# A change to a kernel

A Trainium2 kernel in raw Bass. Each change is traced through the code before it is run; then its result is given, and at the end why.

## The inputs

From the reference program:

~~~python
kernel_name = 'mk_prb_d4_jaxref_r8_f64f32'
~~~

The reference program's inputs, by name, type and shape:

~~~text
L0_attn_x: float32 [8, 512, 128]
L0_attn_Wqkv: float32 [128, 384]
L0_attn_Wproj: float32 [128, 128]
L0_attn_bproj: float32 [128]
L0_attn_q_scale: float32 [8]
L0_attn_k_scale: float32 [8]
L0_ffn_gate_w: float32 [10, 128]
L0_ffn_gate_b: float32 [10]
L0_ffn_expert_w: float32 [8, 128, 128]
L0_ffn_expert_b: float32 [8, 128]
L1_attn_Wq: float32 [64, 128]
L1_attn_bq: float32 [64]
L1_attn_Wk: float32 [64, 128]
L1_attn_bk: float32 [64]
L1_attn_Wv: float32 [64, 128]
L1_attn_bv: float32 [64]
L1_attn_decay: float32 [64]
L1_attn_Wo: float32 [128, 64]
L1_attn_bo: float32 [128]
L1_ffn_gate_w: float32 [8, 128]
L1_ffn_w1: float32 [8, 128, 128]
L1_ffn_w2: float32 [8, 128, 128]
L2_attn_Wq: float32 [512, 128]
L2_attn_Wk: float32 [512, 128]
L2_attn_Wv: float32 [1024, 128]
L2_ffn_w1_w: float32 [512, 128]
L2_ffn_w1_s: float32 [512]
L2_ffn_w2_w: float32 [512, 128]
L2_ffn_w2_s: float32 [512]
L2_ffn_h1_w: float32 [512, 512]
L2_ffn_h1_s: float32 [512]
L2_ffn_h2_w: float32 [512, 512]
L2_ffn_h2_s: float32 [512]
L2_ffn_w3_w: float32 [128, 512]
L2_ffn_w3_s: float32 [128]
L3_attn_xw: float32 [128]
L3_attn_rW: float32 [128, 128]
L3_attn_kW: float32 [128, 128]
L3_attn_vW: float32 [128, 128]
L3_attn_gW: float32 [128, 128]
L3_attn_r_la: float32 [64, 128]
L3_attn_r_lb: float32 [128, 64]
L3_attn_r_ll: float32 [128]
L3_attn_k_la: float32 [64, 128]
L3_attn_k_lb: float32 [128, 64]
L3_attn_k_ll: float32 [128]
L3_attn_v_la: float32 [64, 128]
L3_attn_v_lb: float32 [128, 64]
L3_attn_v_ll: float32 [128]
L3_attn_g_la: float32 [64, 128]
L3_attn_g_lb: float32 [128, 64]
L3_attn_g_ll: float32 [128]
L3_attn_d_la: float32 [64, 128]
L3_attn_d_lb: float32 [128, 64]
L3_attn_d_ll: float32 [128]
L3_attn_ln_w: float32 [8]
L3_attn_ln_b: float32 [8]
L3_attn_oW: float32 [128, 128]
L3_attn_init_state: float32 [16, 8, 8]
L3_attn_u: float32 [128]
L3_ffn_W1: float32 [512, 128]
L3_ffn_b1: float32 [512]
L3_ffn_W2: float32 [128, 512]
L3_ffn_b2: float32 [128]
~~~

## The kernel

This version passes the check below. Parts that the changes do not touch are left out, as marked.

~~~python
from contextlib import ExitStack
import numpy as np
import concourse.bass as bass
from concourse import mybir
F32 = mybir.dt.float32
BF16 = mybir.dt.bfloat16
ALU = mybir.AluOpType
ACT = mybir.ActivationFunctionType
AX_X = mybir.AxisListType.X
B, T, D = 8, 512, 128
NTOK = B * T
P = 128
# ... lines 13 to 16 left out
E0, E0_TRUE = 10, 8
# ... lines 18 to 70 left out
def packed(v):
# ... lines 72 to 75 left out
    first = {
# ... lines 77 to 82 left out
        "expert0": f["L0_ffn_expert_w"].transpose(1, 0, 2).reshape(P, -1),
# ... lines 84 to 136 left out
def single(a):
    return a.bitcast(mybir.dt.float32r)
def at(b, n=T):
    return bass.ts(b, n)
# ... lines 141 to 150 left out
def layer_norm(nc, ctx, sh, xc, ps, x_loaded=None):
    mean_done, centred, squared, var_done, rstd_done, normed = (
        ctx.enter_context(nc.semaphore(n))
        for n in ("mean_done", "centred", "squared", "var_done", "rstd_done", "normed"))
    x, xn, w = sh["x"], sh["xn"], sh["common"]
# ... lines 156 to 165 left out
    def tensor(pe):
        def mean(b):
            nc.tensor.matmul(ps[:, b, :], w["mean_all"], x[:, at(b)], start=True, stop=True).then_inc(mean_done, 1)
        def variance(b):
            pe.wait_ge(squared, b + 1)
            nc.tensor.matmul(ps[:, b, :], w["mean_all"], xn[:, at(b)], start=True, stop=True).then_inc(var_done, 1)
# ... lines 172 to 178 left out
    def vector(dve):
        def centre(b):
            dve.wait_ge(mean_done, b + 1)
            nc.vector.tensor_tensor(xc[:, at(b)], x[:, at(b)], ps[:, b, :], ALU.subtract).then_inc(centred, 1)
        def scale(b):
            dve.wait_ge(rstd_done, b + 1)
            nc.vector.tensor_tensor(xn[:, at(b)], xc[:, at(b)], xn[:, at(b)], ALU.mult).then_inc(normed, 1)
        ahead(dve, 4, centre, scale)
    def scalar(act):
        def square(b):
            act.wait_ge(centred, b + 1)
            nc.scalar.activation(xn[:, at(b)], xc[:, at(b)], ACT.Square).then_inc(squared, 1)
        def rstd(b):
            act.wait_ge(var_done, b + 1)
            nc.scalar.activation(xn[:, at(b)], ps[:, b, :], ACT.Ln, bias=sh["eps"][:, 0:1])
            act.drain()
            nc.scalar.activation(xn[:, at(b)], xn[:, at(b)], ACT.Exp, scale=-0.5).then_inc(rstd_done, 1)
# ... lines 196 to 198 left out
def gate_logits(nc, pe, xn, gate, ps, n, normed, done):
    for t in range(NT):
        if t % NBLK == 0:
            pe.wait_ge(normed, t // NBLK + 1)
        last = nc.tensor.matmul(ps[:, 0, t * n:(t + 1) * n], xn[:, t * P:(t + 1) * P], gate,
# ... lines 204 to 207 left out
def probabilities(nc, dve, lg, stat, exped_in, exped, n):
    nc.vector.reduce_max(stat[:, 0:NT], lg[:, :, :], AX_X)
    dve.drain()
    nc.vector.tensor_tensor(lg[:, :, :], lg[:, :, :], over(stat[:, 0:NT], n), ALU.subtract).then_inc(exped_in, 1)
    dve.wait_ge(exped, 1)
    nc.vector.reduce_sum(stat[:, 0:NT], lg[:, :, :], AX_X)
    dve.drain()
    nc.vector.reciprocal(stat[:, NT:2 * NT], stat[:, 0:NT])
    dve.drain()
    nc.vector.tensor_tensor(lg[:, :, :], lg[:, :, :], over(stat[:, NT:2 * NT], n), ALU.mult)
    dve.drain()
def precedence(nc, dve, p, first, n):
    for e in range(n):
        for others, before in ((slice(0, e), ALU.is_ge), (slice(e, n), ALU.is_gt)):
            count = others.stop - others.start
            if count:
                nc.vector.tensor_tensor(first[:, :, e, others], p[:, :, others], over(p[:, :, e], count), before)
    dve.drain()
def layer0_norm(nc, sh):
    x, xn, w = sh["x"], sh["xn"], sh["w"][0]
    with ExitStack() as ctx:
        xc = ctx.enter_context(nc.sbuf_tensor("n0_xc", [P, NTOK], F32))
        ps = ctx.enter_context(nc.psum_tensor("n0_ps", [P, 8, 512], F32))
        logits_done = ctx.enter_context(nc.semaphore("logits_done"))
        ln_pe, ln_dve, ln_act, normed = layer_norm(nc, ctx, sh, xc, ps, sh["x_loaded"])
        block = ctx.enter_context(nc.Block())
        @block.sync
        def _(sp):
            sp.dma_start(sh["common"].tensor[:, :], sh["common_dram"]).then_inc(sh["common_loaded"], 16)
            for half in range(2):
                cols = slice(half * NTOK // 2, (half + 1) * NTOK // 2)
                sp.dma_start(x[:, cols], sh["x_dram"][:, cols]).then_inc(sh["x_loaded"][half], 16)
            sp.dma_start(w.tensor[:, :], sh["w_dram"][0]).then_inc(sh["w_loaded"][0], 16)
        @block.tensor
        def _(pe):
            ln_pe(pe)
            pe.wait_ge(sh["w_loaded"][0], 16)
            gate_logits(nc, pe, xn, w["gate0"], ps, E0, normed, logits_done)
        @block.scalar
        def _(act):
            nc.scalar.preload_act_table_set("natural_log_exp_and_others")
            ln_act(act)
        @block.vector
        def _(dve):
            nc.vector.memset(sh["eps"][:, 0:1], EPS).then_inc(sh["eps_set"], 1)
            nc.vector.memset(sh["eps"][:, 1:2], 1.0).then_inc(sh["eps_set"], 1)
            ln_dve(dve)
            dve.wait_ge(logits_done, 1)
            nc.vector.tensor_tensor(sh["logits0"][:, :, :], ps[:, 0, 0:NT * E0].rearrange("p (t e) -> p t e", e=E0),
                                    w["gate0_b"].unsqueeze(1).broadcast_to([P, NT, E0]), ALU.add)
SETS = H0
LAG = 2
BOUND0 = float(HD0)
RING0 = 3
def ring_order0():
    order = [("qk", 0), ("v", 0), ("ms", 0), ("rep", 0, 0), ("rep", 0, 1)]
    for b in range(B):
        for s in range(SETS):
            order += [("s", b, s, 0), ("s", b, s, 1)]
            if s in (0, 1):
                order.append(("rep", b, 2 + s))
            if s == 2 and b + 1 < B:
                order.append(("qk", b + 1))
            if s == 3 and b > 0:
                order.append(("nd", b - 1))
            if s == 5 and b + 1 < B:
                order.append(("v", b + 1))
            if s == 7 and b + 1 < B:
                order.append(("ms", b + 1))
            if s in (14, 15) and b + 1 < B:
                order.append(("rep", b + 1, s - 14))
    return order + [("nd", B - 1)]
def layer0_mix(nc, sh):
    x, xn, w = sh["x"], sh["xn"], sh["w"][0]
    turn_of = {use: n for n, use in enumerate(ring_order0())}
    with ExitStack() as ctx:
        sb = lambda name, shape, dt=F32: ctx.enter_context(nc.sbuf_tensor(name, shape, dt))
        sem = lambda name: ctx.enter_context(nc.semaphore(name))
        stacks = {"q": [sb(f"q_stack{i}", [P, 4, T]) for i in range(2)],
                  "k": [sb(f"k_stack{i}", [P, 4, T]) for i in range(2)]}
        sel = sb("sel", [P, 4, P])
        v = [sb(f"v{i}", [P, NBLK, H0, 32]) for i in range(2)]
        probs = [sb(f"probs0_{i}", [P, 4, T]) for i in range(3)]
        qk, sq, inv = sb("qk", [P, 2, T]), sb("sq", [P, 2, T]), sb("inv", [P, 2, T])
        high, low = sb("qk_high", [P, 2, T]), sb("qk_low", [P, 2, T])
        o_sb = sb("o_sb", [P, 4, T])
# ... lines 294 to 300 stand in the diff
        bound = sb("bound", [P, 12])
        ps_ring = ctx.enter_context(nc.psum_tensor("ps_ring0", [P, RING0, 2, 512], F32))
        ps_o = ctx.enter_context(nc.psum_tensor("ps_o", [P, 512], F32))
        ps_y = ctx.enter_context(nc.psum_tensor("ps_y", [P, 512], F32))
        ring_done = [sem(f"ring0_done{i}") for i in range(RING0)]
        ring_read = [sem(f"ring0_read{i}") for i in range(RING0)]
        padded = sem("padded")
        sel_ready = sem("sel_ready")
        bound_ready = sem("bound_ready")
        squared, inv_ready = sem("squared"), sem("inv_ready")
        scaled = sem("scaled")
        split_ready = sem("split_ready")
# ... lines 313 to 318 stand in the diff
            sem(n) for n in ("exp_in", "exp_out", "combined", "turned", "cw_rows_ready", "cw_stored"))
        block = ctx.enter_context(nc.Block())
        def empty(eng, use):
            n = turn_of[use]
            if n >= RING0:
                eng.wait_ge(ring_read[n % RING0], n // RING0)
            return ps_ring[:, n % RING0, :, :], ring_done[n % RING0]
        def filled(eng, use):
            n = turn_of[use]
            eng.wait_ge(ring_done[n % RING0], n // RING0 + 1)
            return ps_ring[:, n % RING0, :, :], ring_read[n % RING0]
        def was_read(eng, use):
            n = turn_of[use]
            eng.wait_ge(ring_read[n % RING0], n // RING0 + 1)
        @block.sync
        def _(sp):
            sp.wait_ge(cw_ready, 1)
            to = sh["cw_dram"].rearrange("e (k t p) -> k t e p", k=2, p=P)
            for k in range(2):
                sp.dma_start(to[k], cw_rows[:, k, :]).then_inc(cw_stored, 16)
            sp.wait_ge(cw_stored, 32)
            for b in range(B):
                if b:
                    sp.wait_ge(xe_ready, b * E0_TRUE)
                    sp.wait_ge(biased, b)
                here = sh["cw_dram"][:, at(b)]
                sp.dma_start(cwb[:, :, :], here.unsqueeze(0).broadcast_to([P, E0_TRUE, T])).then_inc(cw_loaded, 16)
                sp.dma_start(cwT[:, :], here).then_inc(cw_loaded, 16)
        @block.gpsimd
        def _(pool):
# ... lines 349 to 357 stand in the diff
            def rms(b, step):
                if step == 0:
                    ps, read = filled(act, ("ms", b))
                    if b:
                        act.wait_ge(scaled, b)
                    nc.scalar.activation(inv[:, :, :], ps, ACT.Ln, bias=bound[:, 8:9]).then_inc(read, 1)
                elif step == 1:
                    nc.scalar.activation(inv[:, :, :], inv[:, :, :], ACT.Exp, scale=0.5)
                elif step == 2:
                    nc.scalar.activation(inv[:, :, :], inv[:, :, :], ACT.Ln, bias=bound[:, 9:10])
                else:
                    nc.scalar.activation(inv[:, :, :], inv[:, :, :], ACT.Exp, scale=-1.0).then_inc(inv_ready, 1)
                act.drain()
            act.wait_ge(exp_in, 1)
            nc.scalar.activation(lg[:, :, :], lg[:, :, :], ACT.Exp).then_inc(exp_out, 1)
            act.wait_ge(bound_ready, 1)
            for step in range(4):
                rms(0, step)
            for b in range(B):
                for s in range(SETS):
                    n = b * SETS + s
                    if n >= 3:
                        act.wait_ge(pv_done, n - 2)
                    for half in range(2):
                        ps, read = filled(act, ("s", b, s, half))
                        nc.scalar.activation(probs[n % 3][:, 2 * half:2 * half + 2, :], ps, ACT.Exp,
                                             scale=float(HD0) ** -0.5).then_inc(read, 1)
                    if b + 1 < B and 7 <= s < 11:
                        rms(b + 1, s - 7)
# ... lines 387 to 392 stand in the diff
            dve.drain()
            nc.vector.reduce_max(bound[:, 8:9], bound[:, 0:8], AX_X)
            dve.drain()
            nc.vector.tensor_scalar(bound[:, 11:12], w["shift_row"], bound[:, 8:9], -BOUND0, ALU.mult, ALU.mult)
            nc.vector.tensor_copy(bound[:, 10:11], w["shift_row"])
            dve.drain()
            nc.vector.memset(bound[:, 8:9], 2.0 ** -63)
            nc.vector.memset(bound[:, 9:10], 1e-8).then_inc(bound_ready, 1)
            def take_qk(b):
                ps, read = filled(dve, ("qk", b))
                nc.vector.tensor_copy(qk[:, :, :], ps).then_inc(read, 1)
            def take_v(b):
                ps, read = filled(dve, ("v", b))
                if b > 1:
                    dve.wait_ge(pv_done, (b - 1) * SETS)
                nc.vector.tensor_copy(v[b % 2][:, :, :, 0:8], ps[:, 0, :].rearrange("p (m h c) -> p m h c", m=NBLK, c=8)
                                      ).then_inc(read, 1)
            def scale_qk(b):
                dve.wait_ge(inv_ready, b + 1)
                for n, scale in enumerate(("qs_col", "ks_col")):
                    last = nc.vector.scalar_tensor_tensor(qk[:, n, :], qk[:, n, :], w[scale], inv[:, n, :], ALU.mult, ALU.mult)
                last.then_inc(scaled, 1)
                dve.drain()
                nc.vector.tensor_copy(single(high[:, :, :]), qk[:, :, :])
                dve.drain()
                nc.vector.tensor_tensor(single(low[:, :, :]), qk[:, :, :], high[:, :, :], ALU.subtract).then_inc(split_ready, 1)
            def take_rep(b, i):
                name, n = ("q", "k")[i % 2], i // 2
                ps, read = filled(dve, ("rep", b, i))
                nc.vector.tensor_scalar(single(stacks[name][b % 2][:, 2 * n:2 * n + 2, :]), ps,
                                        bound[:, 10 + i % 2:11 + i % 2], None, ALU.add).then_inc(read, 1)
            def copy_o(b, g):
                dve.wait_ge(pv_done, b * SETS + 4 * g + 4)
                if b:
                    filled(dve, ("nd", b - 1))
                nc.vector.tensor_copy(o_sb[:, g, :], ps_o[:, :]).then_inc(o_copied, 1)
            def weigh(b, e):
                n = b * E0_TRUE + e
                if e == 0:
# ... lines 432 to 438 stand in the diff
                dve.drain()
            def divide(b, half):
                part = slice(half * T // 2, (half + 1) * T // 2)
                nc.vector.reciprocal(rden[:, part], nd[:, 1, part])
                dve.drain()
                if b:
                    dve.wait_ge(y_done, b)
                nc.vector.tensor_tensor(on[:, part], nd[:, 0, part], rden[:, part], ALU.mult).then_inc(on_ready, 1)
            def add(b):
                dve.wait_ge(y_done, b + 1)
                nc.vector.scalar_tensor_tensor(x[:, at(b)], ps_y[:, :], w["bproj0"], x[:, at(b)],
                                               ALU.add, ALU.add).then_inc(x_added, 1)
            def route_start():
                nc.vector.reduce_max(stat[:, 0:NT], lg[:, :, :], AX_X)
                dve.drain()
                nc.vector.tensor_tensor(lg[:, :, :], lg[:, :, :], over(stat[:, 0:NT], E0), ALU.subtract).then_inc(exp_in, 1)
            def route_probs():
                dve.wait_ge(exp_out, 1)
                nc.vector.reduce_sum(stat[:, 0:NT], lg[:, :, :], AX_X)
                dve.drain()
                nc.vector.reciprocal(stat[:, NT:2 * NT], stat[:, 0:NT])
                dve.drain()
                nc.vector.tensor_tensor(lg[:, :, :], lg[:, :, :], over(stat[:, NT:2 * NT], E0), ALU.mult)
                dve.drain()
            def route():
                precedence(nc, dve, lg, first, E0)
                nc.vector.reduce_sum(rank[:, :, :], first[:, :, :, :], AX_X)
                dve.drain()
                nc.vector.tensor_scalar(rank[:, :, :], rank[:, :, :], 1.5, None, ALU.is_lt)
                dve.drain()
                nc.vector.tensor_tensor(cw[:, :, :], lg[:, :, 0:E0_TRUE], rank[:, :, 0:E0_TRUE], ALU.mult)
                dve.drain()
                nc.vector.reduce_sum(stat[:, 0:NT], cw[:, :, :], AX_X)
                dve.drain()
                nc.vector.tensor_scalar(stat[:, NT:2 * NT], stat[:, 0:NT], 0.0, None, ALU.is_le)
                dve.drain()
                nc.vector.tensor_tensor(stat[:, 0:NT], stat[:, 0:NT], stat[:, NT:2 * NT], ALU.add)
                dve.drain()
                nc.vector.reciprocal(stat[:, 2 * NT:3 * NT], stat[:, 0:NT])
                dve.drain()
                nc.vector.tensor_tensor(cw[:, :, :], cw[:, :, :], over(stat[:, 2 * NT:3 * NT], E0_TRUE),
                                        ALU.mult).then_inc(combined, 1)
            route_start()
            take_qk(0)
            take_v(0)
            route_probs()
            scale_qk(0)
            take_rep(0, 0)
            take_rep(0, 1)
            for b in range(B):
                follows = b + 1 < B
                take_rep(b, 2)
                take_rep(b, 3)
                if follows:
                    take_qk(b + 1)
                if b == 0:
                    route()
                    dve.wait_ge(turned, 1)
                    nc.vector.tensor_copy(cw_rows[:, :, :], ps_y[:, 0:2 * P].rearrange("p (k c) -> p k c", k=2)).then_inc(cw_ready, 1)
                if b:
                    copy_o(b - 1, 3)
                    take_nd(b - 1)
                    divide(b - 1, 0)
                    divide(b - 1, 1)
                copy_o(b, 0)
                if follows:
                    take_v(b + 1)
                if b:
                    weigh(b, 0)
                    weigh(b, 1)
                    add(b - 1)
                    weigh(b, 2)
                    copy_o(b, 1)
                    weigh(b, 3)
                    weigh(b, 4)
                    weigh(b, 5)
                else:
                    copy_o(b, 1)
                    weigh(b, 0)
                    weigh(b, 1)
                    weigh(b, 2)
                if follows:
                    scale_qk(b + 1)
                if b == 0:
                    weigh(b, 3)
                copy_o(b, 2)
                for e in range(6 if b else 4, E0_TRUE):
                    weigh(b, e)
                if follows:
                    take_rep(b + 1, 0)
                    take_rep(b + 1, 1)
            copy_o(B - 1, 3)
            take_nd(B - 1)
            divide(B - 1, 0)
            divide(B - 1, 1)
            add(B - 1)
        @block.tensor
        def _(pe):
            def project(b, n):
                ps, done = empty(pe, ("qk", b))
                if b == 0 and n == 0:
                    pe.wait_ge(sh["w_loaded"][0], 16)
                last = nc.tensor.matmul(ps[:, n, :], w["wq0" if n == 0 else "wk0"], xn[:, at(b)], start=True, stop=True)
                if n == 1:
                    last.then_inc(done, 1)
            def project_v(b):
                ps, done = empty(pe, ("v", b))
                for m in range(NBLK):
                    last = nc.tensor.matmul(ps[:, 0, m * P:(m + 1) * P], xn[:, b * T + m * P:b * T + (m + 1) * P], w["wv0"],
                                            start=True, stop=True)
                last.then_inc(done, 1)
            def mean_square(b, n):
                ps, done = empty(pe, ("ms", b))
                pe.wait_ge(squared, b + 1)
                last = nc.tensor.matmul(ps[:, n, :], sh["common"]["mean_head"], sq[:, n, :], start=True, stop=True)
                if n == 1:
                    last.then_inc(done, 1)
            def replicate(b, i):
                n, pair = i % 2, i // 2
                ps, done = empty(pe, ("rep", b, i))
                pe.wait_ge(split_ready, b + 1)
                for part, of in enumerate((high, low)):
                    for k in range(2):
                        rows = slice(32 * (2 * pair + k), 32 * (2 * pair + k) + 32)
                        last = nc.tensor.matmul(ps[:, k, :], single(sel[rows, 2 * n + part, :]), single(of[rows, n, :]),
                                                start=(part == 0), stop=(part == 1))
                last.then_inc(done, 1)
            def scores(b, s, half):
                g, m = s // 4, s % 4
                ps, done = empty(pe, ("s", b, s, half))
                if half == 0 and m == 0 and g in (0, 2):
                    was_read(pe, ("rep", b, g))
                    was_read(pe, ("rep", b, g + 1))
                for k in range(2):
                    rows = slice(32 * (2 * half + k), 32 * (2 * half + k) + 32)
                    last = nc.tensor.matmul(ps[:, k, :], single(stacks["k"][b % 2][rows, g, m * P:(m + 1) * P]),
                                            single(stacks["q"][b % 2][rows, g, :]), start=True, stop=True)
                last.then_inc(done, 1)
            def times_v(n):
                b, s = n // SETS, n % SETS
                g, m = s // 4, s % 4
                was_read(pe, ("s", b, s, 0))
                was_read(pe, ("s", b, s, 1))
                if m == 0:
                    was_read(pe, ("v", b))
                    if n:
                        pe.wait_ge(o_copied, b * 4 + g)
                for j in range(4):
                    last = nc.tensor.matmul(ps_o[32 * j:32 * j + 32, :], v[b % 2][:, m, 4 * g + j, :], probs[n % 3][:, j, :],
                                            start=(m == 0), stop=(m == NBLK - 1))
                last.then_inc(pv_done, 1)
            def place(b, n):
                ps, done = empty(pe, ("nd", b))
                pe.wait_ge(o_copied, b * 4 + 4)
                for g in range(4):
                    last = nc.tensor.matmul(ps[32 * g:32 * g + 32, n, :], w["place"][:, n * 32:n * 32 + 32], o_sb[:, g, :],
                                            start=True, stop=True)
                if n == 1:
                    last.then_inc(done, 1)
            def expert(b, e):
# ... lines 599 to 607 stand in the diff
            def output(b):
                pe.wait_ge(on_ready, 2 * b + 2)
                nc.tensor.matmul(ps_y[:, :], w["wproj0"], on[:, :], start=False, stop=True).then_inc(y_done, 1)
            def turn_cw():
                pe.wait_ge(combined, 1)
                for k in range(2):
                    last = nc.tensor.transpose(ps_y[:, k * P:(k + 1) * P],
                                               cw[:, :, :].rearrange("p (k t) e -> p k (t e)", k=2)[:, k, :],
                                               sh["common"]["ident"])
                last.then_inc(turned, 1)
            project(0, 0)
            project(0, 1)
            project_v(0)
            mean_square(0, 0)
            mean_square(0, 1)
            pe.wait_ge(sel_ready, 1)
            pe.wait_ge(padded, 4)
            replicate(0, 0)
            replicate(0, 1)
            for b in range(B):
                follows = b + 1 < B
                for s in range(SETS):
                    scores(b, s, 0)
                    scores(b, s, 1)
                    if s in (0, 1):
                        replicate(b, 2 + s)
                    if s == 3 and b == 0:
                        turn_cw()
                    if b and s == 3:
                        place(b - 1, 0)
                        place(b - 1, 1)
                    if b and s == 6:
                        output(b - 1)
                    if follows:
                        if s == 2:
                            project(b + 1, 0)
                            project(b + 1, 1)
                        if s == 5:
                            project_v(b + 1)
                        if s == 7:
                            mean_square(b + 1, 0)
                            mean_square(b + 1, 1)
                        if s in (14, 15):
                            replicate(b + 1, s - 14)
                    if b:
                        if s >= 8:
                            expert(b, s - 8)
                    elif s >= 12:
                        if s == 12:
                            pe.wait_ge(cw_ready, 1)
                        expert(b, 2 * (s - 12))
                        expert(b, 2 * (s - 12) + 1)
                    if s == 15:
                        expert_bias(b)
                    n = b * SETS + s - LAG
                    if n >= 0:
                        times_v(n)
            for n in range(B * SETS - LAG, B * SETS):
                times_v(n)
            place(B - 1, 0)
            place(B - 1, 1)
            output(B - 1)
WAYS1 = 8
HS1 = 8
LEAD1 = 6
FIRST1 = [0, 2]
FIRST_PIECE = 4
STEPS1 = 9
BANK_LOGITS, BANK_COUNT, BANK_QV, BANK_K, BANK_KT, BANK_VT, BANK_A, BANK_S = range(8)
BANK_O, BANK_TURN = BANK_LOGITS, BANK_COUNT
def layer1_route_and_attend(nc, sh):
    x, xn, w = sh["x"], sh["xn"], sh["w"][1]
    with ExitStack() as ctx:
        sb = lambda name, shape, dt=F32: ctx.enter_context(nc.sbuf_tensor(name, shape, dt))
        sem = lambda name: ctx.enter_context(nc.semaphore(name))
        xc = sh["attended1"][:, :, :].rearrange("p b t -> p (b t)")
        pr = sb("n1_prob", [P, NT, E1])
        first = sb("n1_first", [P, NT, E1, E1])
        tie = xc[:, NTOK // 2:].rearrange("p (t e f) -> p t e f", e=E1, f=E1)
        rank = sb("n1_rank", [P, NT, E1])
# ... lines 688 to 723 left out
        def piece(b):
            n = sh["w"][2].width // (B + 1 - FIRST_PIECE)
            return slice((b - FIRST_PIECE) * n, (b - FIRST_PIECE + 1) * n)
# ... lines 727 to 735 left out
        def _(pe):
            def project(b):
                if b:
                    pe.wait_ge(qk_read, 2 * b)
                nc.tensor.matmul(ps[:, BANK_QV, :], w["wqv1"], xn[:, at(b)], start=True, stop=True).then_inc(qk_done, 1)
                nc.tensor.matmul(ps[0:DS, BANK_K, :], w["wk1"], xn[:, at(b)], start=True, stop=True).then_inc(qk_done, 1)
            def turn_kv(b):
# ... lines 743 to 745 left out
                for m in range(NBLK):
                    tokens = slice(m * P, (m + 1) * P)
# ... lines 748 to 752 left out
            def within(b):
                if b:
                    pe.wait_ge(a_read, b)
                for m in range(NBLK):
                    tokens = slice(m * P, (m + 1) * P)
# ... lines 758 to 800 left out
            gate_logits(nc, pe, xn, w["gate1"], ps, E1, normed, logits_done)
# ... lines 802 to 820 left out
        def _(act):
            copy = lambda to, of: nc.scalar.activation(to, of, ACT.Copy)
# ... lines 823 to 846 left out
            for b in range(B + 1):
# ... lines 848 to 873 left out
                if b >= FIRST_PIECE:
                    nc.scalar.activation(single(sh["w2_high"].tensor[:, piece(b)]), sh["w"][2].tensor[:, piece(b)], ACT.Copy
                                         ).then_inc(high_ready, 1)
        @block.gpsimd
        def _(pool):
# ... lines 879 to 888 left out
            for b in range(B + 1):
# ... lines 890 to 912 left out
                if b >= FIRST_PIECE:
                    pool.wait_ge(high_ready, b - FIRST_PIECE + 1)
                    last = nc.gpsimd.tensor_tensor(single(sh["w2_low"].tensor[:, piece(b)]), sh["w"][2].tensor[:, piece(b)],
                                                   sh["w2_high"].tensor[:, piece(b)], ALU.subtract)
# ... lines 917 to 920 left out
        def _(dve):
# ... lines 922 to 937 left out
            nc.vector.tensor_tensor(rank[:, :, :], pr[:, :, :], rank[:, :, :], ALU.subtract)
# ... lines 939 to 941 left out
            nc.vector.tensor_scalar(mass[:, :, :], mass[:, :, :], 1.0, 1e9, ALU.subtract, ALU.mult)
# ... lines 943 to 982 left out
def layer1_experts(nc, sh):
    x, xn, w = sh["x"], sh["xn"], sh["w"][1]
    with ExitStack() as ctx:
        sb = lambda name, shape, dt=F32: ctx.enter_context(nc.sbuf_tensor(name, shape, dt))
        sem = lambda name: ctx.enter_context(nc.semaphore(name))
# ... lines 988 to 991 left out
        ps_y = ctx.enter_context(nc.psum_tensor("ps_y1", [P, 2, 512], F32))
# ... lines 993 to 998 left out
        def _(sp):
            sp.wait_ge(sh["scores_stored"], 16)
            for e, end in zip(FIRST1, FIRST1[1:] + [E1]):
                sp.dma_start(score[0][:, e:end, :], sh["score_dram"][e:end, at(0)].unsqueeze(0).broadcast_to([P, end - e, T])
                             ).then_inc(first_loaded[e], 16)
            for b in range(1, B):
                if b > 1:
                    sp.wait_ge(hs_ready, (b - 1) * E1)
                sp.dma_start(score[b % 2][:, :, :], sh["score_dram"][:, at(b)].unsqueeze(0).broadcast_to([P, E1, T])
# ... lines 1008 to 1016 left out
        def _(dve):
# ... lines 1018 to 1028 left out
            def add(b):
                dve.wait_ge(down_done, (b + 1) * E1)
                nc.vector.scalar_tensor_tensor(x[:, at(b)], ps_y[:, b % 2, :], w["bo1"], x[:, at(b)], ALU.add, ALU.add
                                               ).then_inc(x_added, 1)
            for b in range(B):
                nc.vector.tensor_tensor(x[:, at(b)], x[:, at(b)], xn[:, at(b)], ALU.add)
# ... lines 1035 to 1042 left out
        def _(pe):
            def up(n):
# ... lines 1045 to 1047 left out
                nc.tensor.matmul(ps_h[:, n % 4, :], w["up1"][:, e * F1:(e + 1) * F1], xn[:, at(b)], start=True, stop=True).then_inc(up_done, 1)
            def down(n):
                b, e = n // E1, n % E1
                pe.wait_ge(hs_ready, n + 1)
                nc.tensor.matmul(ps_y[:, b % 2, :], w["down1"][:, e * P:(e + 1) * P], hs[:, n % 3, :],
                                 start=False, stop=(e == E1 - 1)).then_inc(down_done, 1)
            def unproject(b):
                if b > 1:
                    pe.wait_ge(x_added, b - 1)
                nc.tensor.matmul(ps_y[:, b % 2, :], w["wo1"], sh["attended1"][:, b, :], start=True, stop=False)
# ... lines 1058 to 1120 left out
def split_products(nc, out, a, b, start=True, stop=True):
    terms = ((a[1], b[0]), (a[0], b[1]), (a[0], b[0]))
    for n, (lhsT, rhs) in enumerate(terms):
        last = nc.tensor.matmul(out, single(lhsT), single(rhs), start=(start and n == 0), stop=(stop and n == 2))
    return last
def layer2_mix(nc, sh):
# ... lines 1127 to 1130 left out
    with ExitStack() as ctx:
        sb = lambda name, shape, dt=F32: ctx.enter_context(nc.sbuf_tensor(name, shape, dt))
        sem = lambda name: ctx.enter_context(nc.semaphore(name))
# ... lines 1134 to 1197 left out
        def _(pool):
# ... lines 1199 to 1201 left out
            for b in range(B):
                pool.wait_ge(xh_ready, b + 1)
                nc.gpsimd.tensor_tensor(single(xl[:, :]), xb[:, :], xh[:, :], ALU.subtract).then_inc(xl_ready, 1)
                for t in range(FT):
                    pool.wait_ge(gate_high_ready, b * FT + t + 1)
                    nc.gpsimd.tensor_tensor(single(gate_low[:, t, :]), raw[:, t % 2, :], gate_high[:, t, :], ALU.subtract
                                            ).then_inc(gate_low_ready, 1)
        @block.scalar
        def _(act):
# ... lines 1211 to 1218 left out
            def take_high(b, name, i):
                ps, _ = filled(act, (name, b, i))
                nc.scalar.activation(single(high[name][:, 2 * i:2 * i + 2, :]), ps, ACT.Copy).then_inc(high_ready, 1)
# ... lines 1222 to 1268 left out
        def _(dve):
            def centre(b):
                ps, read = filled(dve, ("mean", b))
                nc.vector.tensor_tensor(xc[:, :], x[:, at(b)], ps[:, 0, :], ALU.subtract).then_inc(read, 1)
                dve.drain()
                dve.sem_inc(squared, 1)
            def normed(b):
# ... lines 1276 to 1281 left out
                nc.vector.tensor_copy(single(xh[:, :]), xb[:, :]).then_inc(xh_ready, 1)
            def take_low(b, name, i):
# ... lines 1284 to 1286 left out
                nc.vector.tensor_tensor(single(low[name][:, 2 * i:2 * i + 2, :]), ps, high[name][:, 2 * i:2 * i + 2, :],
                                        ALU.subtract).then_inc(read, 1)
            def take_gate(b, t):
# ... lines 1290 to 1300 left out
                nc.vector.tensor_copy(single(gate_high[:, t, :]), raw[:, t % 2, :]).then_inc(gate_high_ready, 1)
# ... lines 1302 to 1307 left out
            def take_rows(b, p):
# ... lines 1309 to 1312 left out
                nc.vector.tensor_copy(single(rows[:, n % 2, :]), ps[0:2 * NBLK, 0, 0:P]).then_inc(read, 1)
# ... lines 1314 to 1327 left out
            def add_attention(b):
                ps, read = top_filled(dve, ("att", b))
                nc.vector.tensor_tensor(x[:, at(b)], x[:, at(b)], ps[:, 0, :], ALU.add).then_inc(read, 1)
            def add_hidden(b):
                ps, read = filled(dve, ("y", b))
                nc.vector.scalar_tensor_tensor(x[:, at(b)], ps[:, 0, :], w["s3_2"], x[:, at(b)], ALU.mult, ALU.add).then_inc(read, 1)
            nc.vector.tensor_scalar(half_s1[:, :], w["s1_2"], 0.5, None, ALU.mult)
            nc.vector.tensor_copy(single(ones_row[:, :]), w["ones_row2"]).then_inc(ones_ready, 1)
# ... lines 1336 to 1366 left out
        def _(pe):
            def weight(name, first, n=P):
                return wh[name][:, first:first + n], wl[name][:, first:first + n]
            def average(b, name, of):
# ... lines 1371 to 1373 left out
                nc.tensor.matmul(ps[:, 0, :], mean_all, of, start=True, stop=True).then_inc(done, 1)
            def project(b, name, i):
                ps, done = empty(pe, (name, b, i))
                for j in range(2):
                    last = split_products(nc, ps[:, j, :], weight(f"w{name}2", (2 * i + j) * P), (xh[:, :], xl[:, :]))
                last.then_inc(done, 1)
            def gates(b, t):
                ps, done = empty(pe, ("gate", b, t))
                for j, name in enumerate(("w1_2", "w2_2")):
                    last = split_products(nc, ps[:, j, :], weight(name, t * P), (xh[:, :], xl[:, :]))
                last.then_inc(done, 1)
            def values(b, m):
                ps, done = empty(pe, ("v", b, m))
                tokens = slice(m * P, (m + 1) * P)
                for j in range(2):
                    last = split_products(nc, ps[:, j, :], (xh[:, tokens], xl[:, tokens]), weight("wv2", j * T, T))
                last.then_inc(done, 1)
            def hide1(b, i, between):
                ps, done = empty(pe, ("h1", b, i))
                for j in range(2):
                    t = 2 * i + j
                    for kt in range(FT):
                        if i == 0 and j == 0:
                            pe.wait_ge(gate_low_ready, b * FT + kt + 1)
                        last = split_products(nc, ps[:, j, :], weight("h1_2", kt * T + t * P),
# ... lines 1399 to 1424 left out
            def head_rows(j):
                return slice(64 * j, 64 * j + 64)
            def maxima(b, p, m):
# ... lines 1428 to 1431 left out
                for j in range(2):
                    last = nc.tensor.matmul(ps[:, j, :], single(high["q"][head_rows(j), p, m * P:(m + 1) * P]),
                                            single(high["k"][head_rows(j), p, :]), start=True, stop=True)
# ... lines 1435 to 1444 left out
            def scores(b, p, m):
# ... lines 1446 to 1449 left out
                keys = slice(m * P, (m + 1) * P)
                for i, (lhsT, rhs) in enumerate(((low["k"], high["q"]), (high["k"], low["q"]), (high["k"], high["q"]))):
                    for j in range(2):
                        nc.tensor.matmul(ps[:, j, :], single(lhsT[head_rows(j), p, keys]), single(rhs[head_rows(j), p, :]),
                                         start=(i == 0), stop=False)
                for j in range(2):
                    last = nc.tensor.matmul(ps[:, j, :], single(ones_row[head_rows(j), :]), single(sh_row[n % 2][head_rows(j), :]),
                                            start=False, stop=True)
                last.then_inc(done, 1)
            def times_v(b, p, s):
# ... lines 1460 to 1470 left out
                for k in range(2):
                    queries = slice((2 * i + k) * P, (2 * i + k + 1) * P)
# ... lines 1473 to 1482 left out
            average(0, "mean", x[:, at(0)])
# ... lines 1484 to 1486 left out
            for b in range(B):
# ... lines 1488 to 1508 left out
                if b + 1 < B:
                    average(b + 1, "mean", x[:, at(b + 1)])
# ... lines 1511 to 1536 left out
        self.before = 0 if b is None else len(STARTS)
# ... lines 1538 to 1543 left out
def layer3_mix(nc, sh):
    x, xn, w = sh["x"], sh["xn"], sh["w"][4]
    mean_all, mean_head = sh["common"]["mean_all"], sh["common"]["mean_head"]
    with ExitStack() as ctx:
        sb = lambda name, shape, dt=F32: ctx.enter_context(nc.sbuf_tensor(name, shape, dt))
        sem = lambda name: ctx.enter_context(nc.semaphore(name))
# ... lines 1550 to 1571 left out
        ps_y = ctx.enter_context(nc.psum_tensor("ps_y3", [P, 512], F32))
# ... lines 1573 to 1597 left out
        def ternary_weight(nc_engine, eng, n):
# ... lines 1599 to 1602 left out
            nc_engine.tensor_tensor(tern[n][:, :], tern[n][:, :], mag[n][:, :], ALU.subtract)
            eng.drain()
            nc_engine.tensor_tensor(tern[n][:, :], tern[n][:, :], m, ALU.subtract)
# ... lines 1606 to 1615 left out
        def _(pool):
# ... lines 1617 to 1619 left out
            nc.gpsimd.tensor_tensor(single(vw_low[:, :]), vw, vw_high[:, :], ALU.subtract).then_inc(vw_ready, 1)
            pool.drain()
            def turn_program(turn):
                a, b = turn.a, turn.b
                if a is not None:
                    pool.wait_ge(xv_ready, a)
                    nc.gpsimd.tensor_tensor(dx[:, 1:T], xn[:, bass.ds(a * T, T - 1)], xn[:, bass.ds(a * T + 1, T - 1)], ALU.subtract)
                    pool.drain()
                    nc.gpsimd.tensor_tensor(dx[:, 0:1], zero[:, :], xn[:, bass.ds(a * T, 1)], ALU.subtract).then_inc(dx_ready, 1)
# ... lines 1629 to 1689 left out
        def _(dve):
            dve.wait_ge(sh["w_loaded"][4], 16)
            nc.vector.tensor_copy(single(vw_high[:, :]), vw).then_inc(vw_high_ready, 1)
# ... lines 1693 to 1697 left out
            nc.vector.tensor_scalar(bound[:, 0:2], ps_y[:, 0:2], 1.0 / FF, 1e-8, ALU.mult, ALU.max)
# ... lines 1699 to 1704 left out
            def turn_program(turn):
# ... lines 1706 to 1724 left out
                if a is not None:
                    dve.wait_ge(dx_ready, a + 1)
                    nc.vector.scalar_tensor_tensor(lerp[:, :], dx[:, :], w["xw"], xn[:, at(a)], ALU.mult, ALU.add).then_inc(lerp_ready, 1)
# ... lines 1728 to 1740 left out
                if a is not None:
                    dve.drain()
                    nc.vector.tensor_tensor(xv[:, :], xv[:, :], xn[:, at(a)], ALU.add)
                    dve.drain()
                    nc.vector.tensor_copy(single(xv_high[:, :]), xv[:, :])
                    dve.drain()
                    nc.vector.tensor_tensor(single(xv_low[:, :]), xv[:, :], xv_high[:, :], ALU.subtract).then_inc(xv_ready, 1)
                if b is not None:
# ... lines 1749 to 1752 left out
                    nc.vector.tensor_tensor(y[:, :], y[:, :], ps_y[:, :], ALU.add).then_inc(y_ready, 1)
                    dve.wait_ge(y_mean, b + 1)
                    nc.vector.tensor_tensor(yc[:, :], y[:, :], ps_y[:, :], ALU.subtract).then_inc(centred, 1)
# ... lines 1756 to 1766 left out
                if b is not None:
                    dve.wait_ge(out_done, b + 1)
                    nc.vector.scalar_tensor_tensor(x[:, at(b)], ps_x[:, :], w["b2_3"], x[:, at(b)], ALU.add, ALU.add).then_inc(x_added, 1)
# ... lines 1770 to 1773 left out
        def _(pe):
            pe.sem_inc(picked, 3)
            pe.wait_ge(summed3, 2)
            nc.tensor.matmul(ps_y[:, 0:2], mean_all, row_sum[:, :], start=True, stop=True).then_inc(scaled, 1)
# ... lines 1778 to 1782 left out
            def turn_program(turn):
                a, b = turn.a, turn.b
                def v_product(name, part):
                    bank = turn.bank(name)
                    pe.wait_ge(ring_read[bank], turn.earlier(name))
                    cols = slice(part * P, (part + 1) * P)
                    split_products(nc, ps_r[:, bank, :], (vw_high[:, cols], vw_low[:, cols]),
# ... lines 1790 to 1803 left out
                def pick(j):
# ... lines 1805 to 1809 left out
                    nc.tensor.matmul(ps_y[:, :], w["pick_j"][:, j * P:(j + 1) * P], rs[:, j % 4, :],
                                     start=(j == 0), stop=(j == HD3 - 1)).then_inc(picked, 1)
                def lora(name, of, tanh_of):
# ... lines 1813 to 1815 left out
                    product(name, (f"lb_{of}", th[tanh_of[3:]][:, :]))
                def written(of):
                    pe.wait_ge(ring_read[turn.bank(of)], turn.earlier(of) + 1)
                def up(t):
# ... lines 1820 to 1822 left out
                    nc.tensor.matmul(ps_f[:, t % 2, :], w["W1_3"][:, t * P:(t + 1) * P], xn[:, at(b)], start=True, stop=True).then_inc(up_done, 1)
# ... lines 1824 to 1846 left out
                if a is not None:
                    written("lb_d")
                    product("la_dd", ("la_d", xn[:, at(a)]), ("la_d", dmix["d"][:, :]))
# ... lines 1850 to 1866 left out
                if a is not None:
                    for n in "rk":
                        written(f"lb_{n}")
                        product(n, (f"{n}W", xn[:, at(a)]), (f"{n}W", dmix[n][:, :]))
                if b is not None:
                    pe.wait_ge(y_ready, b + 1)
                    nc.tensor.matmul(ps_y[:, :], mean_head, y[:, :], start=True, stop=True).then_inc(y_mean, 1)
# ... lines 1874 to 1878 left out
                if a is not None:
                    written("lb_g")
                    product("g", ("gW", xn[:, at(a)]), ("gW", dmix["g"][:, :]))
# ... lines 1882 to 1890 left out
def program(nc, x_dram, packs_dram, packs_width, out):
    with ExitStack() as top:
        sem = lambda name: top.enter_context(nc.semaphore(name))
        sb = lambda ctx, name, shape: ctx.enter_context(nc.sbuf_tensor(name, shape, F32))
        sh = {
            "x": sb(top, "x", [P, NTOK]), "xn": sb(top, "xn", [P, NTOK]), "eps": sb(top, "eps", [P, 2]),
            "x_dram": x_dram, "common_dram": packs_dram[0], "w_dram": packs_dram[1:], "w": {},
            "out": out,
            "cw_dram": nc.dram_tensor("combine_by_expert", (E0_TRUE, NTOK), F32, kind="Internal").ap(),
# ... lines 1900 to 1954 left out
~~~

## The check

Each version is built for the chip and then run in the instruction-level simulator with its race detector on. The run must end, and the outputs must be finite and agree with the reference within bounds. A version can fail by a data race, a semaphore race, a deadlock, NaN or inf, wrong values, a read of memory that it has not written, or a refusal by the build. The simulator fills memory that was never written with NaN and refuses most reads of bytes that still belong to an earlier tile.

## Change 1, to the kernel above

~~~diff
--- before.py
+++ after.py
@@ -294,7 +294,9 @@
         nd, rden, on = sb("nd", [P, 2, T]), sb("rden", [P, T]), sb("on", [P, T])
         cwb = sb("cwb", [P, E0_TRUE, T])
         cwT = sb("cwT", [E0_TRUE, T])
-        xe = sb("xe", [P, 3, T])
+        xe, xe_high, xe_low = (sb(n, [P, 3, T]) for n in ("xe", "xe_high", "xe_low"))
+        wide = E0_TRUE * P
+        expert_high, expert_low = sb("expert0_high", [P, wide]), sb("expert0_low", [P, wide])
         lg, rank = sh["logits0"], sb("rank0", [P, NT, E0])
         first = cwb[:, :, :].rearrange("p e t -> p (e t)")[:, 0:NT * E0 * E0].rearrange("p (t e f) -> p t e f", t=NT, e=E0)
         stat, cw, cw_rows = sb("stat0", [P, 3 * NT]), sb("cw0", [P, NT, E0_TRUE]), sb("cw_rows0", [P, 2, P])
@@ -313,6 +315,7 @@
         pv_done = sem("pv_done")
         o_copied, on_ready = sem("o_copied"), sem("on_ready")
         xe_ready, xe_used = sem("xe_ready"), sem("xe_used")
+        xe_low_ready, expert_high_ready, expert_ready = sem("xe_low_ready"), sem("expert_high_ready"), sem("expert_ready")
         y_done, x_added = sem("y_done"), sem("x_added")
         cw_loaded, biased = sem("cw_loaded"), sem("biased")
         exp_in, exp_out, combined, turned, cw_ready, cw_stored = (
@@ -349,9 +352,19 @@
             for i in range(2):
                 nc.gpsimd.memset(v[i][:, :, :, 9:32], 0.0).then_inc(padded, 1)
                 nc.gpsimd.memset(v[i][:, :, :, 8:9], 1.0).then_inc(padded, 1)
+            pool.wait_ge(expert_high_ready, 1)
+            nc.gpsimd.tensor_tensor(single(expert_low[:, :]), w["expert0"], expert_high[:, :], ALU.subtract).then_inc(expert_ready, 1)
+            def rest(b):
+                for n in range(b * E0_TRUE, (b + 1) * E0_TRUE):
+                    pool.wait_ge(xe_ready, n + 1)
+                    nc.gpsimd.tensor_tensor(single(xe_low[:, n % 3, :]), xe[:, n % 3, :], xe_high[:, n % 3, :], ALU.subtract
+                                            ).then_inc(xe_low_ready, 1)
             for b in range(B):
                 was_read(pool, ("qk", b))
                 nc.gpsimd.tensor_tensor(sq[:, :, :], qk[:, :, :], qk[:, :, :], ALU.mult).then_inc(squared, 1)
+                if b:
+                    rest(b - 1)
+            rest(B - 1)
         @block.scalar
         def _(act):
             nc.scalar.preload_act_table_set("natural_log_exp_and_others")
@@ -387,6 +400,7 @@
         @block.vector
         def _(dve):
             nc.vector.tensor_tensor(bound[:, 0:8], w["qs_row"], w["ks_row"], ALU.mult)
+            nc.vector.tensor_copy(single(expert_high[:, :]), w["expert0"]).then_inc(expert_high_ready, 1)
             nc.vector.tensor_copy(single(sel[:, :, :]), w["select"].rearrange("p (s c) -> p s c", c=P)).then_inc(sel_ready, 1)
             dve.drain()
             nc.vector.scalar_tensor_tensor(bound[:, 0:8], bound[:, 0:8], -1.0, bound[:, 0:8], ALU.mult, ALU.max)
@@ -432,7 +446,10 @@
                     dve.wait_ge(cw_loaded, b * 32 + 32)
                 if n >= 3:
                     dve.wait_ge(xe_used, n - 2)
-                nc.vector.tensor_tensor(xe[:, n % 3, :], xn[:, at(b)], cwb[:, e, :], ALU.mult).then_inc(xe_ready, 1)
+                    dve.wait_ge(xe_low_ready, n - 2)
+                nc.vector.tensor_tensor(xe[:, n % 3, :], xn[:, at(b)], cwb[:, e, :], ALU.mult)
+                dve.drain()
+                nc.vector.tensor_copy(single(xe_high[:, n % 3, :]), xe[:, n % 3, :]).then_inc(xe_ready, 1)
             def take_nd(b):
                 ps, read = filled(dve, ("nd", b))
                 nc.vector.tensor_copy(nd[:, :, :], ps).then_inc(read, 1)
@@ -599,9 +616,12 @@
                 if e == 0 and b:
                     pe.wait_ge(x_added, b)
                 n = b * E0_TRUE + e
-                pe.wait_ge(xe_ready, n + 1)
-                nc.tensor.matmul(ps_y[:, :], w["expert0"][:, e * P:(e + 1) * P], xe[:, n % 3, :],
-                                 start=(e == 0), stop=False).then_inc(xe_used, 1)
+                pe.wait_ge(xe_low_ready, n + 1)
+                if n == 0:
+                    pe.wait_ge(expert_ready, 1)
+                of = slice(e * P, (e + 1) * P)
+                split_products(nc, ps_y[:, :], (expert_high[:, of], expert_low[:, of]), (xe_high[:, n % 3, :], xe_low[:, n % 3, :]),
+                               e == 0, False).then_inc(xe_used, 1)
             def expert_bias(b):
                 pe.wait_ge(cw_loaded, b * 32 + 32)
                 nc.tensor.matmul(ps_y[:, :], w["expert0_b"][0:E0_TRUE, :], cwT[:, :], start=False, stop=False).then_inc(biased, 1)
~~~

### Trace

1. The hunks, in order.
   - Hunk 1 adds SBUF tensors `xe_high`, `xe_low` ([P, 3, T]) and `expert_high`, `expert_low` ([P, 1024]).
   - Hunk 2 adds semaphores `xe_low_ready`, `expert_high_ready`, `expert_ready`.
   - Hunk 3 adds Pool work: `expert_low`, then `rest(b)`, which writes `xe_low` slot n % 3.
   - Hunk 4 adds a DVE copy of `w["expert0"]` into `expert_high`.
   - Hunk 5 makes `weigh` also wait on `xe_low_ready`, drain, and copy `xe` to `xe_high`; `xe_ready` moves to that copy.
   - Hunk 6 turns the expert matmul into three float32r products into `ps_y`, waiting on `xe_low_ready` instead of `xe_ready`.

2. Space. Growth is 2 × 6144 + 2 × 4096 = 20480 bytes per partition. The mix's older tensors are:
   - stacks 32768, `sel` 2048, `v` 16384, `probs` 24576
   - `qk`/`sq`/`inv` 12288, `high`/`low` 8192, `o_sb` 8192, `nd`/`rden`/`on` 8192
   - `cwb` 16384, `cwT` 2048, `xe` 6144, and about 3760 for `rank`, `stat`, `cw`, `cw_rows`, `bound`.

   That is about 140976, and 161456 with the growth. `x` and `xn` add 32768 and `logits0` 1280, giving 195504. Pack 0, from the names used here, is near 2260 columns, about 9040 bytes, and the common matrices 1536. The sum is near 206100. The Trainium skill's SBUF page gives about 208 KiB usable, so roughly 6.7 KB remain. The lines of `program` that place the other packs are left out, so the total cannot be closed exactly. The whole sync block of the mix is printed and loads no later pack. No overflow is shown.

3. Are the new operands written before they are read? `expert_high` is copied by DVE from `w["expert0"]`. The previous block loaded pack 0: PE there waits `w_loaded[0] >= 16` before `gate_logits`, and DVE waits `logits_done` before its last op, which reads `gate0_b` from the same pack. So the weights are present. Pool waits `expert_high_ready >= 1` before writing `expert_low`. At n == 0 PE waits `expert_ready >= 1`, which follows Pool's read of `expert_high`, so both halves are ordered for PE. The slice `e * P:(e + 1) * P` ends at 1024 for e = 7, matching `wide`. The source is the eight-expert pack reshaped to P rows, and the old matmul used the same 1024 columns.

4. Are the operands legal? Pool touches only SBUF: `xe`, `xe_high`, `xe_low` and the weights. All four matmul operands are written through `single(...)`, the form the float32r reader takes. The output is [P, 512] fp32, one 2 KiB bank. `split_products` is a module-level function and is resolved at call time; it returns its last matmul, so `.then_inc(xe_used, 1)` fires once per expert.

5. Accumulation. For e = 0, start is True only on the first of three terms; the other two, and every later expert, have start False. So the has_written bits are cleared once, and 24 products, the bias and `output` add up. Terms low × high, high × low and high × high leave out only low × low, which is tiny. Before expert (0, 0) PE waits `cw_ready`, so the turned weights have left `ps_y`; for later b it waits `x_added >= b`. The bank is therefore free.

6. Does DVE read `xe` before the write lands? `weigh` writes `xe[:, n % 3, :]`, drains, and then copies. The Trainium skill's VectorE page warns that program order alone does not make such a read safe; the explicit `dve.drain()` stands between them. `xe_ready` now fires on the copy, after the multiply has drained, so Pool sees both `xe` and `xe_high`. The sync engine's `xe_ready >= b * 8` still implies that all reads of `cwb` are over.

7. Slot reuse, by number. At n = 0, 1, 2 slots 0, 1, 2 are fresh. At n = 3 DVE rewrites slot 0 of `xe` and `xe_high`. It has waited `xe_used >= 1` (PE finished expert 0) and `xe_low_ready >= 1` (Pool finished reading both). Pool rewrites `xe_low` slot 0 after `xe_ready >= 4`, which itself followed `xe_used >= 1`, so PE's read of the old `xe_low` is over. At n = 35 the thresholds are 33 and 33; at n = 63 they are 61 and 61. PE reads `xe_high` after `xe_low_ready >= n + 1`, and Pool raised that only after `xe_ready >= n + 1`. Removing PE's direct `xe_ready` wait loses no order.

8. Can Pool's queue lock up? Pool runs sq(0), sq(1), rest(0), sq(2), rest(1), …, sq(7), rest(6), rest(7). For b = 0, `take_qk(1)` precedes `weigh(0, 0)` on DVE, so sq(1) is reached before any low part is needed. DVE's `scale_qk(1)`, issued after three weighs, needs `inv_ready >= 2`; sq(1) precedes rest(0), so that chain is not blocked. Pool in rest(0) waits only for weighs up to n = 7, and `scale_qk(2)` lies after all of them. In turn b, `take_qk(b + 1)` precedes `weigh(b, 0)`, so rest(b) starts in time; for b = 7 it follows rest(6) directly.

9. The tight place on PE is s = 14 and 15 of b = 0. rep (1, 1) sits three ring turns after rep (1, 0), so `replicate(1, 1)` waits for `take_rep(1, 0)`, which follows `weigh(0, 7)`. That weigh needs `xe_used >= 5` and `xe_low_ready >= 5`. Expert 4 runs at s = 14, before `replicate(1, 1)`, and the low parts come from Pool with no direct wait on PE. `copy_o(0, 2)`, before `weigh(0, 4)`, needs `pv_done >= 12`, met by `times_v(11)` at s = 13, before expert 4. The chain moves.

10. Semaphores. Each new one has a single incrementing engine: DVE for `expert_high_ready`, Pool for `expert_ready` and `xe_low_ready`. `xe_low_ready` reaches 64 and waits ask for at most n + 1 = 64. No clears appear, and each has a single incrementing engine, so no wait can be met by a stray increment.

11. Weighing. The riskiest new access is Pool's rewrite of `xe_low` slot n % 3 while PE may still read expert n - 3; DVE's `dve.wait_ge(xe_used, n - 2)`, passed on through `xe_ready`, closes it. The remaining doubt is SBUF space, with omitted allocations. The forecast is a pass.

Verdict before the run: it passes the check (chance of passing: 85 in 100).

### Result

The version passed the check. It also gave the right result on a Trainium2 chip.

## Why change 1 passed

A near version deadlocked:

~~~text
DeadlockException: Deadlock detected!
simulate(): machine quiescent with 21 timeline(s) still parked — deadlock:
  core 0 I-1354: parked on SemWait { wait: SyncWait { sync_type: semaphore, id: 130, ant_name: Some("pv_done"), wait_mode: sem_ge_imm, wait_value: Some(24), wait_reg: None }, receive_overhead_ns: 11 }
  core 0 I-2340: parked on SemWait { wait: SyncWait { sync_type: semaphore, id: 126, ant_name: Some("squared"), wait_mode: sem_ge_imm, wait_value: Some(3), wait_reg: None }, receive_overhead_ns: 29 }
[cut]
~~~

From that version to this one:

~~~diff
--- before.py
+++ after.py
@@ -363,8 +363,7 @@
                 was_read(pool, ("qk", b))
                 nc.gpsimd.tensor_tensor(sq[:, :, :], qk[:, :, :], qk[:, :, :], ALU.mult).then_inc(squared, 1)
-                if b == 1:
-                    rest(0)
                 if b:
-                    rest(b)
+                    rest(b - 1)
+            rest(B - 1)
         @block.scalar
         def _(act):
~~~

The easiest place to break is Pool's single in-order queue, which now carries both the squares and the low parts. `rest(b - 1)` after `sq` of turn b puts sq(2) ahead of rest(1), and the last `rest(B - 1)` stands outside the loop.

The near version ran sq(1), rest(0), rest(1), and only then sq(2). In turn 1 DVE finishes `weigh(1, 2)` (n = 10, `xe_ready` 11) and reaches `copy_o(1, 1)`, which needs `pv_done` >= 16 + 4 + 4 = 24. That is the printed wait, likely DVE's. PE at s = 7 calls `mean_square(2, 0)`, which needs `squared` >= 3, the second printed wait. By then PE has issued `times_v` only up to n = 20, so `pv_done` can reach 21; `times_v(23)` comes at s = 9. Pool, likely one of the cut entries, sits in rest(1) at n = 11, waiting for `xe_ready` >= 12 from `weigh(1, 3)`, which follows `copy_o(1, 1)` on DVE. The three wait in a ring.

In this version sq(2) needs only `take_qk(2)`, which DVE issues before `weigh(1, 0)`, and rest(0), whose weighs all lie in turn 0. The rule comes from the code: program order on each queue plus its waits.

The trace in hindsight. The forecast was right. Step 8 decided it: it lists the order "sq(0), sq(1), rest(0), sq(2), rest(1)" and sets it against `take_qk(b + 1)` and `scale_qk`, which is the property that the near version lacks. Step 11 singles out the `xe_low` slot as riskiest; that access is closed as stated, but the near run broke over queue order, already closed in step 8.

Recounted: 140976, 161456 and 195504 bytes, thresholds 33 and 61, `pv_done` 12, and 24 products all hold.

Step 2 rested on left-out allocations; the successful build settles that space doubt. The simulator run shows no deadlock or race on its schedule, and the chip result was also right.

To carry over. When work that waits for one engine's late output is added to an in-order queue that also feeds the next block, list that queue's order and check that the next block's item (here sq(b + 1)) stands before the first wait that depends on it through the other engines.
